# A change to a kernel

A Trainium2 kernel in raw Bass. Each change is traced through the code before it is run; then its result is given, and at the end why.

## The inputs

From the reference program:

~~~python
kernel_name = 'mk_cond_resid_d2_seqx_r4_b7c9f4'
_drawn_inputs = setup_inputs
def setup_inputs(seed: int=0):
    np.random.seed(seed)
    _w = jnp.asarray
    def _rec_inputs():
        import jax
        import jax.numpy as jnp
        _rk = jax.random.key(seed)
        x = -0.000125 + 0.9999 * jax.random.normal(jax.random.fold_in(_rk, 1), (32, 256, 256), jnp.float32)
        _lenS = 256 - jax.random.randint(jax.random.fold_in(_rk, 7), (32,), 0, max(1, 256 // 4) + 1, jnp.int32)
        _lenS2 = 256 - jax.random.randint(jax.random.fold_in(_rk, 8), (32,), 0, max(1, 256 // 4) + 1, jnp.int32)
        cond_1024 = 0.00782532 + 1.00527 * jax.random.normal(jax.random.fold_in(_rk, 11), (32, 256), jnp.float32)
        return (x, cond_1024)
    x, cond_1024 = _rec_inputs()
    def _L0_cond_setup():
        import jax, jax.numpy as jnp
        import numpy as np
        INV_SQRT2 = 0.7071067811865476
        key = jax.random.key(seed)
        k1, k2, k3, k4 = jax.random.split(key, 4)
        B, N, d = (8, 1024, 256)
        scale = 1.0 / np.sqrt(d)
        return {'v': jax.random.normal(k1, (B, N, d), dtype=jnp.float32), 'q_pool': jax.random.normal(k2, (B, d), dtype=jnp.float32), 'W1': jax.random.normal(k3, (d, d), dtype=jnp.float32) * scale, 'b1': jnp.zeros((d,), dtype=jnp.float32), 'W2': jax.random.normal(k4, (d, d), dtype=jnp.float32) * scale, 'b2': jnp.zeros((d,), dtype=jnp.float32)}
    _L0_cond_all = _L0_cond_setup()
    _L0_cond_in = {k: v for k, v in _L0_cond_all.items() if k in ('W1', 'b1', 'W2', 'b2')}
    del _L0_cond_all
    def _L1_cond_setup():
        import jax, jax.numpy as jnp
        import numpy as np
        N, T, D, H = (64, 128, 256, 256)
        key = jax.random.key(seed)
        k1, k2, k3, k4 = jax.random.split(key, 4)
        x = jax.random.normal(k1, (N, T, D), dtype=jnp.float32)
        h0 = jax.random.normal(k2, (N, H), dtype=jnp.float32)
        Wx = jax.random.normal(k3, (D, H), dtype=jnp.float32) / np.sqrt(D)
        Wh = jax.random.normal(k4, (H, H), dtype=jnp.float32) / np.sqrt(H)
        b = jnp.zeros((H,), dtype=jnp.float32)
        return {'x': x, 'h0': h0, 'Wx': Wx, 'Wh': Wh, 'b': b}
    _L1_cond_all = _L1_cond_setup()
    _L1_cond_in = {k: v for k, v in _L1_cond_all.items() if k in ('Wx', 'Wh', 'b')}
    del _L1_cond_all
    return {'x': x, 'cond_1024': cond_1024, 'L0_cond_W1': _L0_cond_in['W1'], 'L0_cond_b1': _L0_cond_in['b1'], 'L0_cond_W2': _L0_cond_in['W2'], 'L0_cond_b2': _L0_cond_in['b2'], 'L1_cond_Wx': _L1_cond_in['Wx'], 'L1_cond_Wh': _L1_cond_in['Wh'], 'L1_cond_b': _L1_cond_in['b']}
def setup_inputs(seed=0):
    import zlib
    import numpy as np
    out = dict(_drawn_inputs(seed))
    spreads = {'L0_cond_b1': (0.0, 0.8), 'L0_cond_b2': (0.0, 0.8), 'L1_cond_b': (0.0, 0.475)}
    factors = {}
    for name, (base, spread) in spreads.items():
        noise = np.random.default_rng([zlib.crc32(name.encode()), seed]).standard_normal(out[name].shape)
        drawn = base * np.exp(spread * noise) if base else spread * noise
        out[name] = jnp.asarray(drawn.astype(out[name].dtype))
    for name, factor in factors.items():
        out[name] = (out[name] * factor).astype(out[name].dtype)
    return out
~~~

## The kernel

This version passes the check below.

~~~python
from contextlib import ExitStack
import concourse.bass as bass
from concourse import mybir
F32 = mybir.dt.float32
BF16 = mybir.dt.bfloat16
F16 = mybir.dt.float16
ALU = mybir.AluOpType
ACT = mybir.ActivationFunctionType
P = 128
DMA = 16
F16_MAX = 65504.0
def build(nc, x, cond, w1, w2, wx, wh, b_cols, b_rows, out):
    D, T, B = x.shape
    HALVES = D // P
    CS = 16
    CHUNKS = T // CS
    N = CS * B
    PIECES = 8
    assert (B, D, T, HALVES) == (32, 256, 256, 2)
    x_view = x.rearrange("(k p) t b -> p k (t b)", p=P)
    out_view = out.rearrange("(k p) t b -> p k (t b)", p=P)
    with ExitStack() as ctx:
        def sb(name, shape, dt=F32):
            return ctx.enter_context(nc.sbuf_tensor(name, shape, dt))
        def sem(name):
            return ctx.enter_context(nc.semaphore(name))
        w1_t = sb("w1_t", [P, HALVES, D])
        w2_t = sb("w2_t", [P, HALVES, D])
        wx_sb = sb("wx_sb", [P, HALVES, D])
        wh_sb = sb("wh_sb", [P, HALVES, D])
        q_t = sb("q_t", [P, HALVES, B])
        bias = sb("bias", [P, 2 * HALVES])
        half_b2 = sb("half_b2", [P, HALVES])
        ones = sb("ones", [P, 512], BF16)
        wh_a = sb("wh_a", [P, HALVES, D], F16)
        wh_b = sb("wh_b", [P, HALVES, D], BF16)
        wh_c = sb("wh_c", [P, HALVES, D], BF16)
        wh_rest = sb("wh_rest", [P, HALVES, D])
        wh_last = sb("wh_last", [P, HALVES, D])
        BR = 65
        b_in = sb("b_in", [BR, D])
        b_hi = sb("b_hi", [BR, D], BF16)
        b_rest = sb("b_rest", [BR, D])
        b_mid = sb("b_mid", [BR, D], BF16)
        b_last = sb("b_last", [BR, D])
        b_split = sb("b_split", [P, D], BF16)
        z = sb("z", [P, HALVES, B])
        tanh_z = sb("tanh_z", [P, HALVES, B])
        silu2 = sb("silu2", [P, HALVES, B])
        g_t = sb("g_t", [P, HALVES, B])
        x1 = sb("x1", [P, HALVES, T * B])
        h_t = sb("h_t", [P, HALVES, T * B])
        h1 = sb("h1", [P, 2, HALVES, B], F16)
        h2 = sb("h2", [P, 2, HALVES, B], F16)
        pre = [[ctx.enter_context(nc.psum_tensor(f"pre_{s}{e}", [P, CS // 2, HALVES, B], F32)) for e in range(2)]
               for s in range(2)]
        z_ps = [ctx.enter_context(nc.psum_tensor(f"z_ps_{m}", [P, 512], F32)) for m in range(HALVES)]
        warm_ps = ctx.enter_context(nc.psum_tensor("warm_ps", [P, 512], F32))
        cond_loaded = sem("cond_loaded")
        bias_loaded = sem("bias_loaded")
        b_loaded = sem("b_loaded")
        w1_loaded = sem("w1_loaded")
        w2_loaded = sem("w2_loaded")
        wx_loaded = sem("wx_loaded")
        wh_loaded = sem("wh_loaded")
        x_loaded = [sem(f"x_loaded_{c}") for c in range(CHUNKS)]
        ones_ready = sem("ones_ready")
        half_b2_ready = sem("half_b2_ready")
        b_step = sem("b_step")
        b_split_ready = sem("b_split_ready")
        wh_a_ready = sem("wh_a_ready")
        wh_step = sem("wh_step")
        wh_split = sem("wh_split")
        z1_product = sem("z1_product")
        z2_product = sem("z2_product")
        z_ready = sem("z_ready")
        tanh_z1_ready = sem("tanh_z1_ready")
        tanh_z2_ready = sem("tanh_z2_ready")
        silu_ready = sem("silu_ready")
        g_ready = sem("g_ready")
        x1_ready = sem("x1_ready")
        pre_ready = sem("pre_ready")
        h1_ready = sem("h1_ready")
        h_ready = [sem(f"h_ready_{m}") for m in range(HALVES)]
        h2_ready = [sem(f"h2_ready_{m}") for m in range(HALVES)]
        out_ready = sem("out_ready")
        out_stored = sem("out_stored")
        STORES = [(c * CS, CS) for c in range(CHUNKS - 1)] + [(T - 16, 8), (T - 8, 4), (T - 4, 4)]
        block = ctx.enter_context(nc.Block())
        @block.sync
        def _(sp):
            sp.dma_start(w1_t[:], w1.rearrange("(k p) n -> p k n", p=P)).then_inc(w1_loaded, DMA)
            sp.dma_start(b_in[:], b_rows).then_inc(b_loaded, DMA)
            for c in range(CHUNKS):
                sp.dma_start(x1[:, :, c * N:(c + 1) * N], x_view[:, :, c * N:(c + 1) * N])\
                    .then_inc(x_loaded[c], DMA)
                if c == 0:
                    sp.dma_start(wx_sb[:], wx.rearrange("(k p) n -> p k n", p=P)).then_inc(wx_loaded, DMA)
            for first, steps in STORES:
                sp.wait_ge(out_ready, (first + steps) // 2)
                cols = slice(first * B, (first + steps) * B)
                sp.dma_start(out_view[:, :, cols], h_t[:, :, cols]).then_inc(out_stored, DMA)
            sp.wait_ge(out_stored, DMA * len(STORES))
        @block.gpsimd
        def _(pool):
            nc.gpsimd.memset(b_split[:], 0.0).then_inc(b_step, 1)
            pool.wait_ge(wh_a_ready, 1)
            nc.gpsimd.tensor_tensor(wh_rest[:], wh_sb[:], wh_a[:], ALU.subtract).then_inc(wh_step, 1)
            pool.wait_ge(wh_step, 1)
            nc.gpsimd.tensor_copy(wh_b[:], wh_rest[:]).then_inc(wh_step, 1)
            pool.wait_ge(wh_step, 2)
            nc.gpsimd.tensor_tensor(wh_last[:], wh_rest[:], wh_b[:], ALU.subtract).then_inc(wh_step, 1)
            pool.wait_ge(wh_step, 3)
            nc.gpsimd.tensor_copy(wh_c[:], wh_last[:]).then_inc(wh_split, 1)
        @block.scalar
        def _(act):
            act.dma_start(q_t[:], cond.rearrange("(k p) b -> p k b", p=P)).then_inc(cond_loaded, DMA)
            act.dma_start(bias[:], b_cols).then_inc(bias_loaded, DMA)
            act.dma_start(w2_t[:], w2.rearrange("(k p) n -> p k n", p=P)).then_inc(w2_loaded, DMA)
            act.dma_start(wh_sb[:], wh.rearrange("(k p) n -> p k n", p=P)).then_inc(wh_loaded, DMA)
            act.wait_ge(z_ready, HALVES)
            nc.scalar.activation(tanh_z[:], z[:], ACT.Tanh, scale=0.5).then_inc(tanh_z1_ready, 1)
            act.wait_ge(half_b2_ready, 1)
            for m in range(HALVES):
                act.wait_ge(z2_product, m + 1)
                done = nc.scalar.activation(tanh_z[:, m, :], z_ps[m][:, B:2 * B], ACT.Tanh,
                                            bias=half_b2[:, m:m + 1], scale=0.25)
            done.then_inc(tanh_z2_ready, 1)
            for t in range(T):
                s, slot, pos = t % CS, t // CS % 2, t % CS // 2
                z_t = pre[slot][s % 2][:, pos, :, :]
                act.wait_ge(pre_ready, t + 1)
                if t < T - 1:
                    nc.scalar.activation(h1[:, t % 2, :, :], z_t, ACT.Tanh).then_inc(h1_ready, 1)
                for m in range(HALVES):
                    nc.scalar.activation(h_t[:, m, t * B:(t + 1) * B], z_t[:, m, :], ACT.Tanh)\
                        .then_inc(h_ready[m], 1)
        @block.tensor
        def _(pe):
            def warm_up(n):
                for _ in range(n):
                    nc.tensor.matmul(warm_ps[:, 0:256], ones[:, 0:P], ones[:, 0:256], start=True, stop=True)
            def gate_layer(layer, w_t, operand, product):
                for m in range(HALVES):
                    for k in range(HALVES):
                        done = nc.tensor.matmul(z_ps[m][:, layer * B:(layer + 1) * B], w_t[:, k, m * P:(m + 1) * P],
                                                operand[:, k, :], start=(k == 0), stop=(k == HALVES - 1))
                    done.then_inc(product, 1)
            def lay_bias(c, e, m, opens=True):
                nc.tensor.matmul(pre[c % 2][e][:, :, m, :], b_split[:, m * P:(m + 1) * P], ones[:, 0:CS // 2 * B],
                                 start=(opens and m == 0), stop=False, skip_group_check=True)
            def lay_input(c, k, e, m, part):
                steps = slice(part * CS // 4, (part + 1) * CS // 4)
                moving = x1[:, k, c * N:(c + 1) * N].rearrange("p (s e b) -> p s e b", e=2, b=B)[:, steps, e, :]
                return nc.tensor.matmul(pre[c % 2][e][:, steps, m, :], wx_sb[:, k, m * P:(m + 1) * P], moving,
                                        start=False, stop=False, skip_group_check=True)
            def recur(t, k, m, weights, h_part, start=False, stop=False):
                s = t % CS
                return nc.tensor.matmul(pre[t // CS % 2][s % 2][:, s // 2, m, :], weights[:, k, m * P:(m + 1) * P],
                                        h_part, start=start, stop=stop, skip_group_check=True)
            pe.wait_ge(ones_ready, 1)
            warm_up(18)
            pe.wait_ge(cond_loaded, DMA)
            pe.wait_ge(w1_loaded, DMA)
            gate_layer(0, w1_t, q_t, z1_product)
            pe.wait_ge(wh_loaded, DMA)
            for k in range(HALVES):
                for m in range(HALVES):
                    recur(0, k, m, wh_sb, q_t[:, k, :], start=(k == m == 0))
            pe.wait_ge(silu_ready, 1)
            pe.wait_ge(w2_loaded, DMA)
            gate_layer(1, w2_t, silu2, z2_product)
            pe.wait_ge(b_split_ready, 1)
            lay_bias(0, 0, 0, opens=False)
            lay_bias(0, 0, 1)
            lay_bias(0, 1, 0)
            lay_bias(0, 1, 1)
            pe.wait_ge(wx_loaded, DMA)
            for k in range(HALVES):
                pe.wait_ge(x1_ready, k + 1)
                for m in range(HALVES):
                    done = lay_input(0, k, 0, m, 0)
            done.then_inc(pre_ready, 1)
            def fill_first(t):
                if t == 0:
                    for k in range(HALVES):
                        pe.wait_ge(x1_ready, HALVES + k + 1)
                        for m in range(HALVES):
                            lay_input(0, k, 1, m, 0)
                elif t <= 4:
                    k, e = (t - 1) // 2, (t - 1) % 2
                    pe.wait_ge(x1_ready, 4 + 2 * e + k + 1)
                    for m in range(HALVES):
                        lay_input(0, k, e, m, 1)
                elif t in (5, 6):
                    lay_bias(1, t - 5, 0)
                    lay_bias(1, t - 5, 1)
                elif t >= 8:
                    if t == 8:
                        pe.wait_ge(x1_ready, 2 * PIECES)
                    for n in (2 * (t - 8), 2 * (t - 8) + 1):
                        lay_input(1, n // 8, n // 4 % 2, n // 2 % 2, n % 2)
            def fill(t):
                c, s = t // CS, t % CS
                if c == 0:
                    fill_first(t)
                elif c < CHUNKS - 1:
                    if s == 0:
                        pe.wait_ge(x1_ready, PIECES * (c + 2))
                    if s in (0, 2, 4, 6):
                        lay_bias(c + 1, s // 4, s // 2 % 2)
                    if s >= 1:
                        lay_nth(c + 1, s - 1)
                    if s == CS - 1:
                        lay_nth(c + 1, s)
                else:
                    warm_up(2)
            def lay_nth(c, n):
                lay_input(c, n // 2 % 2, n // 8, n // 4 % 2, n % 2)
            for t in range(T):
                if t > 0:
                    h1_last, h2_last = h1[:, (t - 1) % 2, :, :], h2[:, (t - 1) % 2, :, :]
                    pe.wait_ge(h1_ready, t)
                    if t == 1:
                        pe.wait_ge(wh_split, 1)
                    for k in range(HALVES):
                        for m in range(HALVES):
                            for weights in (wh_a, wh_b, wh_c):
                                recur(t, k, m, weights, h1_last[:, k, :])
                    for k in range(HALVES):
                        pe.wait_ge(h2_ready[k], t)
                        for m in range(HALVES):
                            done = recur(t, k, m, wh_a, h2_last[:, k, :], stop=(k == HALVES - 1))
                    done.then_inc(pre_ready, 1)
                fill(t)
        @block.vector
        def _(dve):
            def scale_apart(k, e, part):
                steps = slice(part * CS // 4, (part + 1) * CS // 4)
                cols = x1[:, k, 0:N].rearrange("p (s e b) -> p s e b", e=2, b=B)[:, steps, e, :]
                nc.vector.tensor_tensor(cols, cols, g_t[:, k, :].unsqueeze(1).to_broadcast([P, CS // 4, B]), ALU.mult)\
                    .then_inc(x1_ready, 1)
            def scale(c, n):
                if n == 0:
                    dve.wait_ge(x_loaded[c], DMA)
                k, first = n // 4, c * N + n % 4 * P
                cols = x1[:, k, first:first + P].rearrange("p (s b) -> p s b", b=B)
                nc.vector.tensor_tensor(cols, cols, g_t[:, k, :].unsqueeze(1).to_broadcast([P, CS // 4, B]), ALU.mult)\
                    .then_inc(x1_ready, 1)
            def add_out(t):
                cols = slice(t * B, (t + 2) * B)
                nc.vector.tensor_tensor(h_t[:, :, cols], h_t[:, :, cols], x1[:, :, cols], ALU.add)\
                    .then_inc(out_ready, 1)
            nc.vector.memset(ones[:], 1.0).then_inc(ones_ready, 1)
            dve.wait_ge(bias_loaded, DMA)
            nc.vector.tensor_scalar(half_b2[:], bias[:, HALVES:2 * HALVES], 0.5, None, ALU.mult)\
                .then_inc(half_b2_ready, 1)
            dve.wait_ge(b_loaded, DMA)
            nc.vector.tensor_copy(b_hi[:], b_in[:]).then_inc(b_step, 1)
            dve.wait_ge(b_step, 2)
            nc.vector.tensor_tensor(b_rest[:], b_in[:], b_hi[:], ALU.subtract).then_inc(b_step, 1)
            dve.wait_ge(b_step, 3)
            nc.vector.tensor_copy(b_mid[:], b_rest[:]).then_inc(b_step, 1)
            dve.wait_ge(b_step, 4)
            nc.vector.tensor_tensor(b_last[:], b_rest[:], b_mid[:], ALU.subtract).then_inc(b_step, 1)
            nc.vector.tensor_copy(b_split[0:1, :], b_hi[0:1, :]).then_inc(b_split_ready, 1)
            nc.vector.tensor_copy(b_split[32:33, :], b_mid[32:33, :]).then_inc(b_split_ready, 1)
            dve.wait_ge(b_step, 5)
            nc.vector.tensor_copy(b_split[64:65, :], b_last[64:65, :]).then_inc(b_split_ready, 1)
            for m in range(HALVES):
                dve.wait_ge(z1_product, m + 1)
                nc.vector.tensor_scalar(z[:, m, :], z_ps[m][:, 0:B], bias[:, m:m + 1], None, ALU.add)\
                    .then_inc(z_ready, 1)
            dve.wait_ge(tanh_z1_ready, 1)
            nc.vector.scalar_tensor_tensor(out=silu2[:], in0=tanh_z[:], scalar=1.0, in1=z[:],
                                           op0=ALU.add, op1=ALU.mult).then_inc(silu_ready, 1)
            dve.wait_ge(wh_loaded, DMA)
            nc.vector.tensor_scalar(wh_a[:], wh_sb[:], F16_MAX, -F16_MAX, ALU.min, ALU.max).then_inc(wh_a_ready, 1)
            dve.wait_ge(tanh_z2_ready, 1)
            nc.vector.tensor_scalar(g_t[:], tanh_z[:], 0.5, 2.5, ALU.mult, ALU.add).then_inc(g_ready, 1)
            dve.wait_ge(g_ready, 1)
            dve.wait_ge(x_loaded[0], DMA)
            for part in range(2):
                for e in range(2):
                    for k in range(HALVES):
                        scale_apart(k, e, part)
            for t in range(T):
                c, s = t // CS, t % CS
                for m in range(HALVES if t < T - 1 else 0):
                    dve.wait_ge(h_ready[m], t + 1)
                    nc.vector.tensor_tensor(h2[:, t % 2, m, :], h_t[:, m, t * B:(t + 1) * B], h1[:, t % 2, m, :],
                                            ALU.subtract).then_inc(h2_ready[m], 1)
                if c == 0:
                    if s < PIECES:
                        scale(1, s)
                    else:
                        scale(2, s - PIECES)
                elif s % 2 == 1 and c + 2 < CHUNKS:
                    scale(c + 2, s // 2)
                if t % 2 == 0 and t >= 2:
                    add_out(t - 2)
            for m in range(HALVES):
                dve.wait_ge(h_ready[m], T)
            add_out(T - 2)
def kernel(**inputs):
    import numpy as np
    import concourse.bacc as bacc
    from concourse.bass_utils import run_bass_kernel_spmd
    b1, b2, b = (np.asarray(inputs[n]) for n in ("L0_cond_b1", "L0_cond_b2", "L1_cond_b"))
    b_rows = np.zeros((65, b.size), b.dtype)
    b_rows[0::32] = b
    laid = {
        "x": np.transpose(inputs["x"], (2, 1, 0)),
        "cond": np.transpose(inputs["cond_1024"]),
        "w1": np.transpose(inputs["L0_cond_W1"]),
        "w2": np.transpose(inputs["L0_cond_W2"]),
        "wx": inputs["L1_cond_Wx"],
        "wh": inputs["L1_cond_Wh"],
        "b_cols": np.concatenate([b1.reshape(-1, P), b2.reshape(-1, P)]).T,
        "b_rows": b_rows,
    }
    nc = bacc.Bacc("TRN2", target_bir_lowering=False, num_devices=1)
    arrays, args = {}, []
    for name, a in laid.items():
        a = np.ascontiguousarray(a)
        arrays[f"in_{name}"] = a
        args.append(nc.dram_tensor(f"in_{name}", a.shape, mybir.dt.from_np(a.dtype), kind="ExternalInput").ap())
    args.append(nc.dram_tensor("out_dram", laid["x"].shape, F32, kind="ExternalOutput").ap())
    build(nc, *args)
    r = run_bass_kernel_spmd(nc, [arrays], core_ids=[0])
    return np.ascontiguousarray(np.transpose(r.results[0]["out_dram"], (2, 1, 0)))
~~~

## The check

Each version is built for the chip and then run in the instruction-level simulator with its race detector on. The run must end, and the outputs must be finite and agree with the reference within bounds. A version can fail by a data race, a semaphore race, a deadlock, NaN or inf, wrong values, a read of memory that it has not written, or a refusal by the build. The simulator fills memory that was never written with NaN and refuses most reads of bytes that still belong to an earlier tile.

## Change 1, to the kernel above

~~~diff
--- before.py
+++ after.py
@@ -9,16 +9,13 @@
 P = 128
 DMA = 16
 F16_MAX = 65504.0
-def build(nc, x, cond, w1, w2, wx, wh, b_cols, b_rows, out):
-    D, T, B = x.shape
-    HALVES = D // P
-    CS = 16
-    CHUNKS = T // CS
-    N = CS * B
+def build(nc, x, cond, w1, w2, wx, wh, b_gate, b_rows, out):
+    CHUNKS, HALVES, N = x.shape[1:]
+    D, B = HALVES * P, cond.shape[2]
+    CS = N // B
+    T = CHUNKS * CS
     PIECES = 8
-    assert (B, D, T, HALVES) == (32, 256, 256, 2)
-    x_view = x.rearrange("(k p) t b -> p k (t b)", p=P)
-    out_view = out.rearrange("(k p) t b -> p k (t b)", p=P)
+    assert (B, D, T, CS) == (32, 256, 256, 16)
     with ExitStack() as ctx:
         def sb(name, shape, dt=F32):
             return ctx.enter_context(nc.sbuf_tensor(name, shape, dt))
@@ -29,8 +26,8 @@
         wx_sb = sb("wx_sb", [P, HALVES, D])
         wh_sb = sb("wh_sb", [P, HALVES, D])
         q_t = sb("q_t", [P, HALVES, B])
-        bias = sb("bias", [P, 2 * HALVES])
-        half_b2 = sb("half_b2", [P, HALVES])
+        gate_b = sb("gate_b", [1, 2, D])
+        factors = sb("factors", [1, 2, B])
         ones = sb("ones", [P, 512], BF16)
         wh_a = sb("wh_a", [P, HALVES, D], F16)
         wh_b = sb("wh_b", [P, HALVES, D], BF16)
@@ -44,36 +41,36 @@
         b_mid = sb("b_mid", [BR, D], BF16)
         b_last = sb("b_last", [BR, D])
         b_split = sb("b_split", [P, D], BF16)
-        z = sb("z", [P, HALVES, B])
         tanh_z = sb("tanh_z", [P, HALVES, B])
         silu2 = sb("silu2", [P, HALVES, B])
         g_t = sb("g_t", [P, HALVES, B])
-        x1 = sb("x1", [P, HALVES, T * B])
-        h_t = sb("h_t", [P, HALVES, T * B])
+        x1 = sb("x1", [P, CHUNKS, HALVES, N])
+        h_t = sb("h_t", [P, CHUNKS, HALVES, N])
         h1 = sb("h1", [P, 2, HALVES, B], F16)
         h2 = sb("h2", [P, 2, HALVES, B], F16)
         pre = [[ctx.enter_context(nc.psum_tensor(f"pre_{s}{e}", [P, CS // 2, HALVES, B], F32)) for e in range(2)]
                for s in range(2)]
-        z_ps = [ctx.enter_context(nc.psum_tensor(f"z_ps_{m}", [P, 512], F32)) for m in range(HALVES)]
+        z_ps = [ctx.enter_context(nc.psum_tensor(f"z_ps_{layer}", [P, 512], F32))[:, 0:HALVES * B]
+                .rearrange("p (m b) -> p m b", b=B) for layer in range(2)]
         warm_ps = ctx.enter_context(nc.psum_tensor("warm_ps", [P, 512], F32))
         cond_loaded = sem("cond_loaded")
-        bias_loaded = sem("bias_loaded")
+        gate_b_loaded = sem("gate_b_loaded")
         b_loaded = sem("b_loaded")
         w1_loaded = sem("w1_loaded")
         w2_loaded = sem("w2_loaded")
         wx_loaded = sem("wx_loaded")
         wh_loaded = sem("wh_loaded")
+        x_first_loaded = sem("x_first_loaded")
         x_loaded = [sem(f"x_loaded_{c}") for c in range(CHUNKS)]
         ones_ready = sem("ones_ready")
-        half_b2_ready = sem("half_b2_ready")
+        factors_ready = sem("factors_ready")
         b_step = sem("b_step")
         b_split_ready = sem("b_split_ready")
-        wh_a_ready = sem("wh_a_ready")
+        wh_b_ready = sem("wh_b_ready")
         wh_step = sem("wh_step")
         wh_split = sem("wh_split")
         z1_product = sem("z1_product")
         z2_product = sem("z2_product")
-        z_ready = sem("z_ready")
         tanh_z1_ready = sem("tanh_z1_ready")
         tanh_z2_ready = sem("tanh_z2_ready")
         silu_ready = sem("silu_ready")
@@ -85,47 +82,54 @@
         h2_ready = [sem(f"h2_ready_{m}") for m in range(HALVES)]
         out_ready = sem("out_ready")
         out_stored = sem("out_stored")
-        STORES = [(c * CS, CS) for c in range(CHUNKS - 1)] + [(T - 16, 8), (T - 8, 4), (T - 4, 4)]
+        STORES = [(c, 0, CS) for c in range(CHUNKS - 1)] + [(CHUNKS - 1, 0, 8), (CHUNKS - 1, 8, 4), (CHUNKS - 1, 12, 4)]
+        FIRST = N // 2
         block = ctx.enter_context(nc.Block())
         @block.sync
         def _(sp):
-            sp.dma_start(w1_t[:], w1.rearrange("(k p) n -> p k n", p=P)).then_inc(w1_loaded, DMA)
-            sp.dma_start(b_in[:], b_rows).then_inc(b_loaded, DMA)
-            for c in range(CHUNKS):
-                sp.dma_start(x1[:, :, c * N:(c + 1) * N], x_view[:, :, c * N:(c + 1) * N])\
-                    .then_inc(x_loaded[c], DMA)
-                if c == 0:
-                    sp.dma_start(wx_sb[:], wx.rearrange("(k p) n -> p k n", p=P)).then_inc(wx_loaded, DMA)
-            for first, steps in STORES:
-                sp.wait_ge(out_ready, (first + steps) // 2)
+            sp.dma_start(w1_t[:], w1).then_inc(w1_loaded, DMA)
+            sp.dma_start(w2_t[:], w2).then_inc(w2_loaded, DMA)
+            sp.dma_start(wx_sb[:], wx).then_inc(wx_loaded, DMA)
+            sp.dma_start(x1[:, 0, :, 0:FIRST], x[:, 0, :, 0:FIRST]).then_inc(x_first_loaded, DMA)
+            sp.dma_start(x1[:, 0, :, FIRST:N], x[:, 0, :, FIRST:N]).then_inc(x_loaded[0], DMA)
+            sp.wait_ge(wh_loaded, DMA)
+            sp.wait_ge(x_first_loaded, DMA)
+            for c in range(1, CHUNKS):
+                sp.dma_start(x1[:, c, :, :], x[:, c, :, :]).then_inc(x_loaded[c], DMA)
+            for c, first, steps in STORES:
+                sp.wait_ge(out_ready, (c * CS + first + steps) // 2)
                 cols = slice(first * B, (first + steps) * B)
-                sp.dma_start(out_view[:, :, cols], h_t[:, :, cols]).then_inc(out_stored, DMA)
+                sp.dma_start(out[:, c, :, cols], h_t[:, c, :, cols]).then_inc(out_stored, DMA)
             sp.wait_ge(out_stored, DMA * len(STORES))
         @block.gpsimd
         def _(pool):
             nc.gpsimd.memset(b_split[:], 0.0).then_inc(b_step, 1)
-            pool.wait_ge(wh_a_ready, 1)
-            nc.gpsimd.tensor_tensor(wh_rest[:], wh_sb[:], wh_a[:], ALU.subtract).then_inc(wh_step, 1)
-            pool.wait_ge(wh_step, 1)
-            nc.gpsimd.tensor_copy(wh_b[:], wh_rest[:]).then_inc(wh_step, 1)
-            pool.wait_ge(wh_step, 2)
+            pool.wait_ge(b_loaded, DMA)
+            nc.gpsimd.tensor_copy(b_hi[:], b_in[:]).then_inc(b_step, 1)
+            pool.wait_ge(b_step, 2)
+            nc.gpsimd.tensor_tensor(b_rest[:], b_in[:], b_hi[:], ALU.subtract).then_inc(b_step, 1)
+            pool.wait_ge(b_step, 3)
+            nc.gpsimd.tensor_copy(b_mid[:], b_rest[:]).then_inc(b_step, 1)
+            pool.wait_ge(b_step, 4)
+            nc.gpsimd.tensor_tensor(b_last[:], b_rest[:], b_mid[:], ALU.subtract).then_inc(b_step, 1)
+            pool.wait_ge(b_step, 5)
+            nc.gpsimd.tensor_copy(b_split[0:1, :], b_hi[0:1, :]).then_inc(b_split_ready, 1)
+            nc.gpsimd.tensor_copy(b_split[32:33, :], b_mid[32:33, :]).then_inc(b_split_ready, 1)
+            nc.gpsimd.tensor_copy(b_split[64:65, :], b_last[64:65, :]).then_inc(b_split_ready, 1)
+            pool.wait_ge(wh_b_ready, 1)
             nc.gpsimd.tensor_tensor(wh_last[:], wh_rest[:], wh_b[:], ALU.subtract).then_inc(wh_step, 1)
             pool.wait_ge(wh_step, 3)
             nc.gpsimd.tensor_copy(wh_c[:], wh_last[:]).then_inc(wh_split, 1)
         @block.scalar
         def _(act):
-            act.dma_start(q_t[:], cond.rearrange("(k p) b -> p k b", p=P)).then_inc(cond_loaded, DMA)
-            act.dma_start(bias[:], b_cols).then_inc(bias_loaded, DMA)
-            act.dma_start(w2_t[:], w2.rearrange("(k p) n -> p k n", p=P)).then_inc(w2_loaded, DMA)
-            act.dma_start(wh_sb[:], wh.rearrange("(k p) n -> p k n", p=P)).then_inc(wh_loaded, DMA)
-            act.wait_ge(z_ready, HALVES)
-            nc.scalar.activation(tanh_z[:], z[:], ACT.Tanh, scale=0.5).then_inc(tanh_z1_ready, 1)
-            act.wait_ge(half_b2_ready, 1)
-            for m in range(HALVES):
-                act.wait_ge(z2_product, m + 1)
-                done = nc.scalar.activation(tanh_z[:, m, :], z_ps[m][:, B:2 * B], ACT.Tanh,
-                                            bias=half_b2[:, m:m + 1], scale=0.25)
-            done.then_inc(tanh_z2_ready, 1)
+            act.dma_start(q_t[:], cond).then_inc(cond_loaded, DMA)
+            act.dma_start(gate_b[:], b_gate).then_inc(gate_b_loaded, DMA)
+            act.dma_start(wh_sb[:], wh).then_inc(wh_loaded, DMA)
+            act.dma_start(b_in[:], b_rows).then_inc(b_loaded, DMA)
+            act.wait_ge(z1_product, 1)
+            nc.scalar.activation(tanh_z[:], z_ps[0], ACT.Tanh, scale=0.5).then_inc(tanh_z1_ready, 1)
+            act.wait_ge(z2_product, 1)
+            nc.scalar.activation(tanh_z[:], z_ps[1], ACT.Tanh, scale=0.25).then_inc(tanh_z2_ready, 1)
             for t in range(T):
                 s, slot, pos = t % CS, t // CS % 2, t % CS // 2
                 z_t = pre[slot][s % 2][:, pos, :, :]
@@ -133,25 +137,29 @@
                 if t < T - 1:
                     nc.scalar.activation(h1[:, t % 2, :, :], z_t, ACT.Tanh).then_inc(h1_ready, 1)
                 for m in range(HALVES):
-                    nc.scalar.activation(h_t[:, m, t * B:(t + 1) * B], z_t[:, m, :], ACT.Tanh)\
+                    nc.scalar.activation(h_t[:, t // CS, m, s * B:(s + 1) * B], z_t[:, m, :], ACT.Tanh)\
                         .then_inc(h_ready[m], 1)
         @block.tensor
         def _(pe):
             def warm_up(n):
                 for _ in range(n):
                     nc.tensor.matmul(warm_ps[:, 0:256], ones[:, 0:P], ones[:, 0:256], start=True, stop=True)
+            def gate_bias(layer):
+                for m in range(HALVES):
+                    nc.tensor.matmul(z_ps[layer][:, m, :], gate_b[:, layer, m * P:(m + 1) * P], factors[:, layer, :],
+                                     start=(m == 0), stop=False, skip_group_check=True)
             def gate_layer(layer, w_t, operand, product):
-                for m in range(HALVES):
-                    for k in range(HALVES):
-                        done = nc.tensor.matmul(z_ps[m][:, layer * B:(layer + 1) * B], w_t[:, k, m * P:(m + 1) * P],
-                                                operand[:, k, :], start=(k == 0), stop=(k == HALVES - 1))
-                    done.then_inc(product, 1)
+                for k in range(HALVES):
+                    for m in range(HALVES):
+                        done = nc.tensor.matmul(z_ps[layer][:, m, :], w_t[:, k, m * P:(m + 1) * P], operand[:, k, :],
+                                                start=False, stop=(k == HALVES - 1), skip_group_check=True)
+                done.then_inc(product, 1)
             def lay_bias(c, e, m, opens=True):
                 nc.tensor.matmul(pre[c % 2][e][:, :, m, :], b_split[:, m * P:(m + 1) * P], ones[:, 0:CS // 2 * B],
                                  start=(opens and m == 0), stop=False, skip_group_check=True)
             def lay_input(c, k, e, m, part):
                 steps = slice(part * CS // 4, (part + 1) * CS // 4)
-                moving = x1[:, k, c * N:(c + 1) * N].rearrange("p (s e b) -> p s e b", e=2, b=B)[:, steps, e, :]
+                moving = x1[:, c, k, :].rearrange("p (s e b) -> p s e b", e=2, b=B)[:, steps, e, :]
                 return nc.tensor.matmul(pre[c % 2][e][:, steps, m, :], wx_sb[:, k, m * P:(m + 1) * P], moving,
                                         start=False, stop=False, skip_group_check=True)
             def recur(t, k, m, weights, h_part, start=False, stop=False):
@@ -159,18 +167,22 @@
                 return nc.tensor.matmul(pre[t // CS % 2][s % 2][:, s // 2, m, :], weights[:, k, m * P:(m + 1) * P],
                                         h_part, start=start, stop=stop, skip_group_check=True)
             pe.wait_ge(ones_ready, 1)
-            warm_up(18)
+            warm_up(14)
+            pe.wait_ge(factors_ready, 2)
+            pe.wait_ge(gate_b_loaded, DMA)
+            gate_bias(0)
             pe.wait_ge(cond_loaded, DMA)
             pe.wait_ge(w1_loaded, DMA)
             gate_layer(0, w1_t, q_t, z1_product)
+            gate_bias(1)
             pe.wait_ge(wh_loaded, DMA)
             for k in range(HALVES):
                 for m in range(HALVES):
                     recur(0, k, m, wh_sb, q_t[:, k, :], start=(k == m == 0))
+            pe.wait_ge(w2_loaded, DMA)
             pe.wait_ge(silu_ready, 1)
-            pe.wait_ge(w2_loaded, DMA)
             gate_layer(1, w2_t, silu2, z2_product)
-            pe.wait_ge(b_split_ready, 1)
+            pe.wait_ge(b_split_ready, 3)
             lay_bias(0, 0, 0, opens=False)
             lay_bias(0, 0, 1)
             lay_bias(0, 1, 0)
@@ -237,50 +249,37 @@
         def _(dve):
             def scale_apart(k, e, part):
                 steps = slice(part * CS // 4, (part + 1) * CS // 4)
-                cols = x1[:, k, 0:N].rearrange("p (s e b) -> p s e b", e=2, b=B)[:, steps, e, :]
+                cols = x1[:, 0, k, :].rearrange("p (s e b) -> p s e b", e=2, b=B)[:, steps, e, :]
                 nc.vector.tensor_tensor(cols, cols, g_t[:, k, :].unsqueeze(1).to_broadcast([P, CS // 4, B]), ALU.mult)\
                     .then_inc(x1_ready, 1)
             def scale(c, n):
                 if n == 0:
                     dve.wait_ge(x_loaded[c], DMA)
-                k, first = n // 4, c * N + n % 4 * P
-                cols = x1[:, k, first:first + P].rearrange("p (s b) -> p s b", b=B)
+                k, first = n // 4, n % 4 * P
+                cols = x1[:, c, k, first:first + P].rearrange("p (s b) -> p s b", b=B)
                 nc.vector.tensor_tensor(cols, cols, g_t[:, k, :].unsqueeze(1).to_broadcast([P, CS // 4, B]), ALU.mult)\
                     .then_inc(x1_ready, 1)
             def add_out(t):
-                cols = slice(t * B, (t + 2) * B)
-                nc.vector.tensor_tensor(h_t[:, :, cols], h_t[:, :, cols], x1[:, :, cols], ALU.add)\
+                c, cols = t // CS, slice(t % CS * B, (t % CS + 2) * B)
+                nc.vector.tensor_tensor(h_t[:, c, :, cols], h_t[:, c, :, cols], x1[:, c, :, cols], ALU.add)\
                     .then_inc(out_ready, 1)
             nc.vector.memset(ones[:], 1.0).then_inc(ones_ready, 1)
-            dve.wait_ge(bias_loaded, DMA)
-            nc.vector.tensor_scalar(half_b2[:], bias[:, HALVES:2 * HALVES], 0.5, None, ALU.mult)\
-                .then_inc(half_b2_ready, 1)
-            dve.wait_ge(b_loaded, DMA)
-            nc.vector.tensor_copy(b_hi[:], b_in[:]).then_inc(b_step, 1)
-            dve.wait_ge(b_step, 2)
-            nc.vector.tensor_tensor(b_rest[:], b_in[:], b_hi[:], ALU.subtract).then_inc(b_step, 1)
-            dve.wait_ge(b_step, 3)
-            nc.vector.tensor_copy(b_mid[:], b_rest[:]).then_inc(b_step, 1)
-            dve.wait_ge(b_step, 4)
-            nc.vector.tensor_tensor(b_last[:], b_rest[:], b_mid[:], ALU.subtract).then_inc(b_step, 1)
-            nc.vector.tensor_copy(b_split[0:1, :], b_hi[0:1, :]).then_inc(b_split_ready, 1)
-            nc.vector.tensor_copy(b_split[32:33, :], b_mid[32:33, :]).then_inc(b_split_ready, 1)
-            dve.wait_ge(b_step, 5)
-            nc.vector.tensor_copy(b_split[64:65, :], b_last[64:65, :]).then_inc(b_split_ready, 1)
-            for m in range(HALVES):
-                dve.wait_ge(z1_product, m + 1)
-                nc.vector.tensor_scalar(z[:, m, :], z_ps[m][:, 0:B], bias[:, m:m + 1], None, ALU.add)\
-                    .then_inc(z_ready, 1)
+            nc.vector.memset(factors[:, 0, :], 1.0).then_inc(factors_ready, 1)
+            nc.vector.memset(factors[:, 1, :], 2.0).then_inc(factors_ready, 1)
             dve.wait_ge(tanh_z1_ready, 1)
-            nc.vector.scalar_tensor_tensor(out=silu2[:], in0=tanh_z[:], scalar=1.0, in1=z[:],
+            nc.vector.scalar_tensor_tensor(out=silu2[:], in0=tanh_z[:], scalar=1.0, in1=z_ps[0],
                                            op0=ALU.add, op1=ALU.mult).then_inc(silu_ready, 1)
             dve.wait_ge(wh_loaded, DMA)
-            nc.vector.tensor_scalar(wh_a[:], wh_sb[:], F16_MAX, -F16_MAX, ALU.min, ALU.max).then_inc(wh_a_ready, 1)
+            nc.vector.tensor_scalar(wh_a[:], wh_sb[:], F16_MAX, -F16_MAX, ALU.min, ALU.max).then_inc(wh_step, 1)
+            dve.wait_ge(wh_step, 1)
+            nc.vector.tensor_tensor(wh_rest[:], wh_sb[:], wh_a[:], ALU.subtract).then_inc(wh_step, 1)
+            dve.wait_ge(wh_step, 2)
+            nc.vector.tensor_copy(wh_b[:], wh_rest[:]).then_inc(wh_b_ready, 1)
             dve.wait_ge(tanh_z2_ready, 1)
             nc.vector.tensor_scalar(g_t[:], tanh_z[:], 0.5, 2.5, ALU.mult, ALU.add).then_inc(g_ready, 1)
             dve.wait_ge(g_ready, 1)
-            dve.wait_ge(x_loaded[0], DMA)
             for part in range(2):
+                dve.wait_ge(x_loaded[0] if part else x_first_loaded, DMA)
                 for e in range(2):
                     for k in range(HALVES):
                         scale_apart(k, e, part)
@@ -288,7 +287,7 @@
                 c, s = t // CS, t % CS
                 for m in range(HALVES if t < T - 1 else 0):
                     dve.wait_ge(h_ready[m], t + 1)
-                    nc.vector.tensor_tensor(h2[:, t % 2, m, :], h_t[:, m, t * B:(t + 1) * B], h1[:, t % 2, m, :],
+                    nc.vector.tensor_tensor(h2[:, t % 2, m, :], h_t[:, c, m, s * B:(s + 1) * B], h1[:, t % 2, m, :],
                                             ALU.subtract).then_inc(h2_ready[m], 1)
                 if c == 0:
                     if s < PIECES:
@@ -306,17 +305,21 @@
     import numpy as np
     import concourse.bacc as bacc
     from concourse.bass_utils import run_bass_kernel_spmd
-    b1, b2, b = (np.asarray(inputs[n]) for n in ("L0_cond_b1", "L0_cond_b2", "L1_cond_b"))
+    def halves_apart(a):
+        return np.asarray(a).reshape(2, P, -1).transpose(1, 0, 2)
+    b = np.asarray(inputs["L1_cond_b"])
     b_rows = np.zeros((65, b.size), b.dtype)
     b_rows[0::32] = b
+    steps, features = inputs["x"].shape[1:]
+    x = np.transpose(inputs["x"], (2, 1, 0)).reshape(2, P, steps // 16, -1)
     laid = {
-        "x": np.transpose(inputs["x"], (2, 1, 0)),
-        "cond": np.transpose(inputs["cond_1024"]),
-        "w1": np.transpose(inputs["L0_cond_W1"]),
-        "w2": np.transpose(inputs["L0_cond_W2"]),
-        "wx": inputs["L1_cond_Wx"],
-        "wh": inputs["L1_cond_Wh"],
-        "b_cols": np.concatenate([b1.reshape(-1, P), b2.reshape(-1, P)]).T,
+        "x": x.transpose(1, 2, 0, 3),
+        "cond": halves_apart(np.transpose(inputs["cond_1024"])),
+        "w1": halves_apart(np.transpose(inputs["L0_cond_W1"])),
+        "w2": halves_apart(np.transpose(inputs["L0_cond_W2"])),
+        "wx": halves_apart(inputs["L1_cond_Wx"]),
+        "wh": halves_apart(inputs["L1_cond_Wh"]),
+        "b_gate": np.stack([inputs["L0_cond_b1"], inputs["L0_cond_b2"]])[None],
         "b_rows": b_rows,
     }
     nc = bacc.Bacc("TRN2", target_bir_lowering=False, num_devices=1)
@@ -328,4 +331,5 @@
     args.append(nc.dram_tensor("out_dram", laid["x"].shape, F32, kind="ExternalOutput").ap())
     build(nc, *args)
     r = run_bass_kernel_spmd(nc, [arrays], core_ids=[0])
-    return np.ascontiguousarray(np.transpose(r.results[0]["out_dram"], (2, 1, 0)))
+    made = r.results[0]["out_dram"].transpose(2, 0, 1, 3).reshape(features, steps, -1)
+    return np.ascontiguousarray(np.transpose(made, (2, 1, 0)))
~~~

### Trace

1. Hunks in order.
- Header: `x`, `out` become `[P, 16, 2, 512]`; CS = 16, T = 256.
- `bias`, `half_b2`, `z` removed; `gate_b` `[1,2,256]`, `factors` `[1,2,32]` added; `x1`, `h_t` become `[P,16,2,512]`.
- `z_ps` becomes one PSUM tensor per layer, viewed `[P,2,32]`.
- Semaphores: new `gate_b_loaded`, `x_first_loaded`, `factors_ready`, `wh_b_ready`; `STORES` as (c, first, steps).
- SP: loads reordered, chunk 0 split at `FIRST` = 256, two new waits.
- Pool: takes the `b_split` chain, loses the first two `wh` steps.
- ACT: both gate tanh read `z_ps` whole; `h_t` reindexed.
- PE: `gate_bias` added, `gate_layer` all `start=False` with one increment; `b_split_ready` wait 1 to 3.
- DVE: `factors` memsets, `silu2` reads `z_ps[0]`, `wh_rest`/`wh_b` moved in, indices redone.
- Host: new layouts in and out.

2. Layouts. `x` as (D,T,B) reshaped to (2,128,16,512) gives (k,p,c,(s b)); `transpose(1,2,0,3)` gives (p,c,k,n), matching `x1`. The output's `transpose(2,0,1,3)` gives (k,p,c,n), reshaped to (256,256,32) = (D,T,B). `halves_apart` yields (p,k,n), the old `"(k p) n -> p k n"`. `cond.shape[2]` = 32. SBUF sizes of `x1` and `h_t` are unchanged, and PSUM is still 4+2+1 tensors of at most 2 KiB.

3. Gate accumulation. Do the written-bits of `z_ps[0]` survive? `gate_bias(0)` m=0 has `start=True`, clears the bank and writes columns 0–31; m=1 finds clear bits at 32–63 and overwrites. `gate_layer` then adds with no further start. This is the idiom of the Trainium skill, "PSUM — Partial Sum Buffer": one first matmul per bank, groups on disjoint columns. `gate_bias(1)` starts in the tensor `z_ps_1`, a full bank of its own; `recur(0,…,start=True)` clears only `pre[0][0]`. Operands: `gate_b[:, layer, m*P:…]` is `[1,128]` fp32 and `factors[:, layer, :]` `[1,32]` fp32, both at partition 0, output `[128,32]`. They are guarded by `factors_ready` ≥ 2 (two memsets) and `gate_b_loaded`.

4. Values. Layer 0 holds W1q + b1·1 = z. Layer 1 holds W2·`silu2` + 2·b2, and `scale=0.25` gives 0.25·W2·`silu2` + 0.5·b2, the old bias `half_b2`. Equal.

5. PSUM readers of `z_ps[0]`. ACT reads after `z1_product` ≥ 1, carried by the last of four matmuls, which complete in program order. DVE reads it as `in1` after `tanh_z1_ready`, so after ACT's read; it is the only PSUM tensor input. `tanh_z` is rewritten after `z2_product`, which follows `silu_ready`, so DVE's read is finished. The removed `z_ready` and `half_b2_ready` waits guarded only removed tensors.

6. `b_step` on Pool. The memset gives 1, the `b_hi` copy gives 2 only when both are complete; subtract 3, `b_mid` 4, `b_last` 5, each waited on at its full count. The three `b_split` copies follow the wait for 5, which covers the memset, and write partitions 0, 32, 64, with input and output on the same partition. All operands are SBUF. PE waits `b_split_ready` ≥ 3, all three increments.

7. `wh_step`. DVE gives 1 (`wh_a`), 2 (`wh_rest`), then `wh_b_ready`. Pool increments to 3 only after `wh_b_ready`, so no wait can be met by a different increment. `wh_split` follows the whole chain and covers `wh_a`, `wh_b`, `wh_c` for PE at t = 1.

8. Split load of chunk 0. `"p (s e b)"` has s stride 64; part 0 is s 0–3, columns 0–255, exactly `0:FIRST`; part 1 is 256–511 under `x_loaded[0]`. `x1_ready` order stays part, e, k: 1–8. PE's prologue waits 1, 2 (part 0, e 0); t = 0 waits 3, 4; t = 1..4 wait 5, 7, 6, 8 for (k,e) = (0,0), (0,1), (1,0), (1,1) of part 1, whose counts are 4+2e+k+1. Consistent. SP's waits on `wh_loaded` and `x_first_loaded` depend on DMAs issued without waits, so no cycle forms.

9. Later chunks. `scale(c, n)`: k = n//4, columns 0, 128, 256, 384, after `x_loaded[c]` at n = 0. Chunk 1 ends at count 16 (`2 * PIECES`), chunk 2 at 24 = 8·(1+2), chunk 15 at 128 = 8·(14+2). Each matches PE's wait.

10. `h_t` indices. ACT at t = 17 writes `[:,1,m,32:64]`; DVE reads the same after `h_ready[m]` ≥ 18. `add_out(14)` at t = 16: c = 0, columns 448–512. `add_out(254)`: c = 15, columns 448–512, after `h_ready` ≥ 256. Does `add_out(t-2)` overwrite columns that the subtract of step t−1 still reads? That subtract's `h2_ready` ≥ t is waited on by PE before `pre_ready` t+1, then `h_ready` t+1, which DVE waits on first. Ordered. The scaled `x1` of chunk c is ordered through `x1_ready`, PE and `h_ready` likewise.

11. Stores. `add_out(u)` is increment u/2+1. Store (0,0,16) waits 8 = `add_out(14)`; (15,0,8) waits 124 = `add_out(246)`, steps 246–247; (15,8,4) waits 126; (15,12,4) waits 128. Eighteen stores, final wait 16·18.

12. Start-up cycle check. DVE waits `tanh_z1_ready` ← ACT ← `z1_product` ← PE ← `ones_ready`, `factors_ready`, issued first on DVE. PE then needs `silu_ready`; DVE goes through the `wh` chain to `tanh_z2_ready` ← `z2_product`, which needs only `silu_ready` and `w2_loaded`. Pool's `b` chain comes before its `wh_b_ready` wait and needs only `b_loaded`. The chain resolves.

13. Neighbours on ACT and PE. The second gate tanh writes `tanh_z` after the first, ordered by `tanh_z1_ready` → `silu_ready` → `z2_product`. While ACT and DVE read `z_ps_0`, PE writes `z_ps_1` and `pre[0][0]`, other banks. While ACT reads `z_ps_1`, PE's `lay_bias` writes `pre[0][0]` and `pre[0][1]`. `lay_bias(0,0,0,opens=False)` adds at position 0, where `recur` set the bits, and overwrites positions 1–7, cleared by the start.

14. Weighing. No unordered access, ambiguous count, cycle or index error was found. The riskiest new access is the start-less `gate_layer` accumulation onto the one-partition fp32 bias matmul in `z_ps[layer]`, closed by `start=(m == 0)` in `gate_bias` and the waits `factors_ready` ≥ 2 and `gate_b_loaded`; next is `b_split`, closed by `pe.wait_ge(b_split_ready, 3)`. The remaining risk is a build check on the single-partition matmul or the Pool copies at partitions 32 and 64, on which the Trainium skill does not say more. The version is expected to pass.

Verdict before the run: it passes the check (chance of passing: 82 in 100).

### Result

The version failed with a data race.

~~~text
RaceCondition: Serialization hazard (Pool instruction with Q7 core 0 reading SBUF partitions 32-47 then Pool instruction with Q7 core 2 reading SBUF partitions 32-47): the earlier instruction is Pool instruction #12 and engine Pool is only synchronized with Pool instructions through #10 when the current instruction issues; two Q7 cores both reading, or both writing, the same 16 SBUF partitions at the same time can corrupt data and hang the Pool engine (seen on trn2 hardware). Make the Pool engine wait for the earlier instruction's completion before it issues the current one.
Earlier instruction:
I-124 :  PL TensorCopy out=[dt.bfloat16@b_split_set+8192:[[256, 1], [1, 256]]] in=[dt.bfloat16@b_mid_set+8192:[[256, 1], [1, 256]]]  update:S[b_split_ready]++1
Current instruction:
I-127 :  PL TensorTensor wait:S[wh_b_ready]>=1 out=[dt.float32@wh_last_set:[[512, 128], [1, 512]]] in=[dt.float32@wh_rest_set:[[512, 128], [1, 512]], dt.bfloat16@wh_b_set:[[512, 128], [1, 512]]] op=AluOpType.subtract  update:S[wh_step]++1
~~~

## Why change 1 failed

Another version passed the same check. Against the failing version:

~~~diff
--- before.py
+++ after.py
@@ -116,6 +116,7 @@
             nc.gpsimd.tensor_copy(b_split[0:1, :], b_hi[0:1, :]).then_inc(b_split_ready, 1)
             nc.gpsimd.tensor_copy(b_split[32:33, :], b_mid[32:33, :]).then_inc(b_split_ready, 1)
             nc.gpsimd.tensor_copy(b_split[64:65, :], b_last[64:65, :]).then_inc(b_split_ready, 1)
+            pool.wait_ge(b_split_ready, 3)
             pool.wait_ge(wh_b_ready, 1)
             nc.gpsimd.tensor_tensor(wh_last[:], wh_rest[:], wh_b[:], ALU.subtract).then_inc(wh_step, 1)
             pool.wait_ge(wh_step, 3)
~~~

The pair is I-124, `tensor_copy(b_split[32:33, :], b_mid[32:33, :])` (offset 8192 = 32·256), and I-127, the 128-partition `wh_last` subtract. They share no bytes. The deciding rule comes from the message: two Q7 cores must not read the same 16 partitions at once. Core 0 reads partitions 32-47 for the copy, core 2 for the subtract.

Pool's last wait on itself, `pool.wait_ge(b_step, 5)`, covers Pool's work through the `b_last` subtract; the message puts Pool's synchronization at #10 and the copy at #12, so the copy lies outside it. I-127 waits only on `wh_b_ready`, raised by DVE, whose chain never passes through `b_split_ready`.

The subtract also stands in the passing kernel. There the copies ran on DVE, every Pool instruction covered all 128 partitions, and `wh_step` ≥ 2 guarded it.

The added `pool.wait_ge(b_split_ready, 3)` needs all three copies complete. It orders the pair, which is a cure, and likely covers the same hazard at `[64:65]`.

The Trainium skill, "GPSIMD Engine Reference", warns that consecutive Pool instructions are no barrier between cores. The message reports corruption and hangs seen on trn2; no chip run is shown here.

The trace in hindsight. Step 6 states nothing false but stops short. It closed the copies with "PE waits `b_split_ready` ≥ 3, all three increments", checking their inputs, the memset and their PE consumer. It assumed that Pool instructions on different tensors need no order. Step 7 looked at the `wh_last` subtract only through `wh_step` and `wh_b_ready`. Step 13 covered "Neighbours on ACT and PE" and never visited Pool, which received the most moved instructions.

The printed Pool block shows the gap: copies starting at partitions 32 and 64, then `pool.wait_ge(wh_b_ready, 1)`, then a 128-partition instruction, with no Pool wait on `b_split_ready`. The `wh_last` subtract is the first Pool instruction after those copies that covers their partitions from a different start.

Step 14's "No unordered access" is false. It named `b_split` a risky access closed by PE's wait, which does not order Pool against itself. It flagged the copies at partitions 32 and 64 only as a build risk and said that the skill does not say more, although the skill warns about unsynchronized Q7 cores. Step 12's claim that `z2_product` "needs only `silu_ready` and `w2_loaded`" leaves out `pe.wait_ge(wh_loaded, DMA)`, which PE passes first; that load is issued without a wait, so no cycle follows. The counts in steps 8 to 11 recount correctly. The trace named no second fault.

To carry over. When instructions that start at a non-zero partition are moved onto GpSimd, check that before each later Pool instruction covering those partitions from a different start, both reading or both writing them, Pool has passed a wait that covers their completion or an explicit drain, even when the tensors differ. A wait on another engine's semaphore orders them only if that engine's chain passes through their completion.
